# A change to a kernel

A Trainium2 kernel in raw Bass. Each change is traced through the code before it is run; then its result is given, and at the end why.

## The inputs

The reference program's inputs, by name, type and shape:

~~~text
x: float32 [4, 256, 256]
ctx_1024: float32 [4, 256, 128]
L0_attn_wq: float32 [512, 256]
L0_attn_wk: float32 [128, 256]
L0_attn_wv: float32 [64, 256]
L0_attn_wo: float32 [256, 256]
L0_attn_lambda_q1: float32 [8]
L0_attn_lambda_k1: float32 [8]
L0_attn_lambda_q2: float32 [8]
L0_attn_lambda_k2: float32 [8]
L0_xattn_Wq: float32 [128, 128]
L0_xattn_bq: float32 [128]
L0_xattn_Wk: float32 [128, 128]
L0_xattn_bk: float32 [128]
L0_ffn_norm1_w: float32 [256]
L0_ffn_norm2_w: float32 [256]
L0_ffn_wq: float32 [256, 2048]
L0_ffn_wk: float32 [256, 512]
L0_ffn_wv: float32 [256, 512]
L0_ffn_wo: float32 [2048, 256]
L0_ffn_gate_w: float32 [256, 8]
L0_ffn_w1: float32 [8, 256, 512]
L0_ffn_w3: float32 [8, 256, 512]
L0_ffn_w2: float32 [8, 512, 256]
~~~

## The kernel

This version passes the check below. Parts that the changes do not touch are left out, as marked.

~~~python
from contextlib import ExitStack
import math
import numpy as np
import concourse.bass as bass
from concourse import mybir
P = 128
B, T, D = 4, 256, 256
TT, DT = T // P, D // P
H1, G1, HD1 = 32, 8, 8
REP1 = H1 // G1
PTN = 5
SLOT = 64
# ... lines 13 to 17 left out
NTOK = B * T
NT = NTOK // P
LAMBDA_INIT = 0.8 - 0.6 * math.exp(-0.3 * 12)
# ... lines 21 to 24 left out
AX = mybir.AxisListType
# ... lines 26 to 29 left out
class Ring:
    def __init__(self, filled, emptied, uses):
        self.filled, self.emptied, self.half = filled, emptied, uses // 2
    def wait_empty(self, eng, b, u):
        eng.wait_ge(self.emptied[u % 2], b * self.half + u // 2 + 1)
    def wait_filled(self, eng, b, u):
        eng.wait_ge(self.filled[u % 2], b * self.half + u // 2 + 1)
    def wait_emptied(self, eng, b, u):
        eng.wait_ge(self.emptied[u % 2], b * self.half + u // 2 + 2)
S_PROJ, S_KT, S_QT, S_MAX, S_QT2, S_EXP, S_USES = 0, 2, 4, 8, 32, 36, 60
A_NAMES = ["q2", "k2", "energy"]
for _g in range(G1):
    A_NAMES += [("pv", _g)] + ([("turn_o", _g - 1)] if _g else [])
A_NAMES += [("turn_o", G1 - 1), "turn_att1", "wo1", "turn_att2", "turn_x1", "x_m"]
A_USE = {name: n for n, name in enumerate(A_NAMES)}
K_NAMES = ["turn_n1", ("v3", 0), ("v3", 1)] + [("p3", c) for c in range((G3 + H3) // 2)]
for _c in range(H3 // 2 + 2):
    K_NAMES += [("pv3", _c - 2)] if _c > 1 else []
    K_NAMES += [("s3", 2 * _c), ("s3", 2 * _c + 1)] if _c < H3 // 2 else []
# ... lines 49 to 54 stand in the diff
    order = [(FRONT, "ctx", 0), (BACK, "n1", 0), (FRONT, "max", 0), (BACK, "n1 scale", 0), (FRONT, "max", 1), (FRONT, "max", 2),
             (FRONT, "energy", 0), (FRONT, "exp2", 0)]
    projections = [("t1", 0), ("v3", 0), ("v3", 1)] + [("p3", c) for c in range((G3 + H3) // 2)]
    maxima = list(range(3, 24))
    while projections:
        order += [(BACK, *projections.pop(0))]
        order += [(FRONT, "max", maxima.pop(0)) for _ in range(min(2, len(maxima)))]
        if not maxima and (FRONT, "packmax", 0) not in order:
            order += [(FRONT, "packmax", 0)]
    order += [(FRONT, "qt2", 0), (FRONT, "qt2", 1)]
    for g in range(G1 + 1):
        order += [(FRONT, "sTa", g)] if g < G1 else []
        order += [(BACK, "pv3", g - 2)] if g > 1 else []
        order += [(BACK, "s3", g), (BACK, "e3", g), (FRONT, "sTb", g)] if g < G1 else []
        order += [(FRONT, "pv", g - 1)] if g else []
# ... lines 70 to 72 left out
    order += [(HEAD, "proj", 0), (BACK, "pv3", G1 - 1), (FRONT, "ot", G1 - 1), (BACK, "wo3", 0), (FRONT, "at", 0), (HEAD, "pack", 0), (BACK, "wo3", 1),
              (FRONT, "wo", 0), (HEAD, "kt", 0), (FRONT, "a2t", 0), (BACK, "wo3", 2), (HEAD, "pack", 1), (FRONT, "x1t", 0),
              (BACK, "wo3", 3), (FRONT, "xm", 0), (HEAD, "kt", 1), (BACK, "n2", 0), (HEAD, "qt", 0), (BACK, "t2", 0),
# ... lines 76 to 79 left out
def decoder_kernel(nc, x, xT, ctxT, w1qkv, w1o, lam, w2q, w2k, b2, nw, w3q, w3k, w3v, w3o, gate,
                   e1, e3, e2, rope1, rope3, out, dbg=None):
    ctx = ExitStack()
    with ctx:
        def sb(name, shape, dt=F32):
            return ctx.enter_context(nc.sbuf_tensor(name, shape, dt))
# ... lines 86 to 91 left out
        def sem(name):
            return ctx.enter_context(nc.semaphore(name))
        psS = ctx.enter_context(nc.psum_tensor("psS", [P, 2, 1024], F32))
        psA = ctx.enter_context(nc.psum_tensor("psA", [P, 2, 512], F32))
        psK = ctx.enter_context(nc.psum_tensor("psK", [P, 2, 512], F32))
        ident = sb("ident", [P, P])
        identb = sb("identb", [P, P], BF16)
        maskb = sb("maskb", [P, P], BF16)
# ... lines 100 to 116 left out
        ew, el, eh, w3, wo3, QK3 = room(
            [("ew", [P, 2, 3072])],
            [("el", [P, 2, 3072], F32R), ("eh", [P, 2, 3072], F32R)],
            [("w3", [P, DT, (H3 + 2 * G3) * HD3]), ("wo3", [P, H3, D]), ("QK3", [P, G3 + H3, T])])
# ... lines 121 to 144 left out
        x2 = sb("x2", [P, TT, D])
# ... lines 146 to 154 left out
        x2b = sb("x2b", [P, TT, D])
        xnb = sb("xnb", [P, TT, D])
# ... lines 157 to 164 left out
        mx3 = sb("mx3", [P, 2, 4])
        sm3 = sb("sm3", [P, 2, 4])
        rc3 = sb("rc3", [P, 2, 4])
        P3 = sb("P3", [P, 2, 2, 384])
        PT3 = sb("PT3", [P, 2, 384])
        O3 = QK3[:, G3:G3 + H3, :]
        n2T_dram = nc.dram_tensor("n2T_dram", (B, P, DT, T), F32, kind="Internal").ap()
        acc_dram = nc.dram_tensor("acc_dram", (B, P, TT, D), F32, kind="Internal").ap()
# ... lines 173 to 204 left out
        S = Ring([sem(f"S_filled{i}") for i in range(2)], [sem(f"S_emptied{i}") for i in range(2)], S_USES)
        A = Ring([sem(f"A_filled{i}") for i in range(2)], [sem(f"A_emptied{i}") for i in range(2)], len(A_NAMES))
        K = Ring([sem(f"K_filled{i}") for i in range(2)], [sem(f"K_emptied{i}") for i in range(2)], len(K_NAMES))
# ... lines 208 to 235 left out
        max3 = sem("max3")
# ... lines 237 to 259 left out
        psT = psS[:, :, :].bitcast(BF16)
        block = ctx.enter_context(nc.Block())
        @block.sync
        def _(sp):
            sp.dma_start(wqkv1[:], w1qkv.rearrange("(k p) n -> p k n", p=P)).then_inc(ld_w1, 16)
            sp.dma_start(rope1s[:], rope1.rearrange("(t p) c d -> p t c d", p=P)).then_inc(ld_w1, 16)
            def load_xT(b):
                sp.dma_start(xTs[:], xT[bass.ds(b, 1), :, :].rearrange("o (k p) t -> p (o k) t", p=P)).then_inc(ld_xT, 16)
            def load_ctx(b):
                sp.dma_start(cTs[:], ctxT[bass.ds(b, 1), :, :].rearrange("o p t -> p (o t)")).then_inc(ld_c, 16)
            def load_x(b):
                sp.dma_start(xs[:], x[bass.ds(b, 1), :, :].rearrange("o (k p) d -> p (o k) d", p=P)).then_inc(ld_x, 16)
            def load_next(b):
                for t in range(TT):
                    S.wait_emptied(sp, b - 1, S_PROJ + t)
                load_xT(b)
                A.wait_emptied(sp, b - 1, A_USE["k2"])
                load_ctx(b)
                A.wait_emptied(sp, b - 1, A_USE["wo1"])
                load_x(b)
# ... lines 280 to 286 stand in the diff
            sp.dma_start(wq2[:], w2q).then_inc(ld_w2, 16)
            sp.dma_start(wk2[:], w2k).then_inc(ld_w2, 16)
            sp.dma_start(b2s[:], b2).then_inc(ld_w2, 16)
            sp.dma_start(nws[:], nw).then_inc(ld_small, 16)
            sp.dma_start(lams[:], lam.partition_broadcast(P)).then_inc(ld_small, 16)
            load_x(0)
            sp.dma_start(wo1[:], w1o.rearrange("(k p) n -> p k n", p=P)).then_inc(ld_w1o, 16)
            sp.dma_start(rope3s[:], rope3).then_inc(ld_w3v, 16)
            sp.dma_start(wv3, w3v.rearrange("(k p) n -> p k n", p=P)).then_inc(ld_w3v, 16)
            sp.dma_start(wk3, w3k.rearrange("(k p) n -> p k n", p=P)).then_inc(ld_w3k, 16)
            sp.dma_start(wq3, w3q.rearrange("(k p) n -> p k n", p=P)).then_inc(ld_w3q, 16)
            sp.dma_start(wo3[:], w3o.rearrange("(k p) n -> p k n", p=P)).then_inc(ld_w3o, 16)
            sp.dma_start(gates[:], gate.rearrange("(k p) n -> p k n", p=P)).then_inc(ld_gate, 16)
            load_next(1)
            with sp.Fori(0, B - 2) as b:
                load_next(b + 2)
                spill(b)
            spill(B - 2)
            def load_expert(e, i):
                for w, lo, k in ((e1, 0, DT), (e3, 1024, DT), (e2, 2048, FT)):
                    sp.dma_start(ew[:, i, lo:lo + 1024].rearrange("p (k f) -> p k f", k=k),
                                 w[bass.ds(e, 1), :, :].rearrange("o (k p) f -> p (o k) f", p=P)).then_inc(ld_e[i], 16)
            A.wait_emptied(sp, B - 1, A_USE["x_m"])
            sp.wait_ge(spilled, 1 + 32 * (B - 1))
            for b in range(B - 1):
# ... lines 312 to 318 stand in the diff
                for i in range(2):
                    sp.wait_ge(Y_filled[1], ep * NT + (i - 1) * NT // 2)
                    load_expert(ep * 2 + i, i)
            for t in range(NT):
                sp.wait_ge(fin_ready, t + 1)
                sp.dma_start(out.rearrange("b (t p) d -> p (b t) d", p=P)[:, t, :], acc[:, t, :]).then_inc(stored, 16)
            sp.wait_ge(stored, 16 * NT)
        @block.tensor
        def _(pe):
            mm = pe.matmul
            def project1(b):
                pe.wait_ge(ld_xT, b * 16 + 16)
                for t in range(TT):
                    S.wait_empty(pe, b, S_PROJ + t)
                    for lo, n in ((0, 512), (512, 192)):
                        for k in range(DT):
                            last = mm(psS[:, t, lo:lo + n], xTs[:, k, t * P:(t + 1) * P], wqkv1[:, k, lo:lo + n],
                                      start=(k == 0), stop=(k == DT - 1))
                    last.then_inc(S.filled[t], 1)
            def queries2(b):
                pe.wait_ge(ld_c, b * 16 + 16)
                for name, w in (("q2", wq2), ("k2", wk2)):
                    u = A_USE[name]
                    A.wait_empty(pe, b, u)
                    mm(psA[:, u % 2, 0:T], w[:], cTs[:], start=True, stop=True).then_inc(A.filled[u % 2], 1)
            def energy2(b):
# ... lines 345 to 347 left out
                for n in range(TT):
                    last = mm(psA[:, u % 2, n * T:(n + 1) * T], q2T[:, 0, n * P:(n + 1) * P], q2T[:, 1, :], start=True, stop=True)
                last.then_inc(A.filled[u % 2], 1)
            def turn(b, u, src):
                S.wait_empty(pe, b, u)
                for j in range(16):
                    last = pe.transpose(psT[:, u % 2, j * P:(j + 1) * P], src(j), identb[:])
                last.then_inc(S.filled[u % 2], 1)
# ... lines 356 to 361 left out
            def max_scores(b, n):
                if n == 0:
                    for u in (S_MAX - 2, S_MAX - 1):
                        S.wait_emptied(pe, b, u)
# ... lines 366 to 368 left out
                S.wait_empty(pe, b, u)
                for j in range(j0, j0 + pairs):
                    w = 2 * keys
                    o = psS[:, u % 2, (j - j0) * w:(j - j0 + 1) * w].rearrange("p (a k) -> p a k", a=2)
                    g = (j * 2) // REP1
                    mm(o, QT[:, s * 16 + j, t * P:(t + 1) * P], KT[:, s * G1 + g, :, 0:keys],
                       start=(j - j0) * w % 512 == 0, stop=True, skip_group_check=True)
                    last = mm(o[:, :, keys - P:keys], identb[:], maskb[:].unsqueeze(1).broadcast_to([P, 2, P]),
                              start=False, stop=True, skip_group_check=True)
                last.then_inc(S.filled[u % 2], 1)
            mask2 = maskTb[:].unsqueeze(1).broadcast_to([P, 2, P])
            def scoresT(b, g):
                if g == 0:
                    for u in (S_QT2 + 2, S_QT2 + 3):
                        S.wait_emptied(pe, b, u)
                u = S_EXP + 3 * g
                for s in range(2):
                    S.wait_empty(pe, b, u + s)
                    for a in range(2):
                        o = psS[:, (u + s) % 2, a * 512:(a + 1) * 512].rearrange("p (j q) -> p j q", q=T)
                        mm(o, KT[:, s * G1 + g, a, 0:P], QT[:, s * 16 + 2 * g:s * 16 + 2 * g + 2, :], start=True, stop=True)
                        last = mm(o[:, :, 0:P], identb[:], mask2, start=False, stop=True, skip_group_check=True)
                    last.then_inc(S.filled[(u + s) % 2], 1)
            def scoresT_second(b, g):
                u = S_EXP + 3 * g + 2
                S.wait_empty(pe, b, u)
                for s in range(2):
                    for a in range(2):
                        o = psS[:, u % 2, s * 512 + a * T:s * 512 + (a + 1) * T]
                        mm(o, KT[:, s * G1 + g, a, P:T], QT[:, s * 16 + 2 * g:s * 16 + 2 * g + 2, P:T], start=True, stop=False)
                        last = mm(o, identb[:], mask2, start=False, stop=True)
                last.then_inc(S.filled[u % 2], 1)
            def values1(b, g):
# ... lines 402 to 404 left out
                for c in (1, 2):
                    S.wait_emptied(pe, b, S_EXP + 3 * g + c)
                for j in range(4):
                    s, a = j // 2, j % 2
                    mm(o[32 * j:32 * j + 32, :], Vx[:, 0, g, :], PT[:, (3 * g + s) % PTN, a * 512:(a + 1) * 512], start=True, stop=True)
                for j in range(4):
                    s, a = j // 2, j % 2
                    last = mm(o[32 * j:32 * j + 32, :].rearrange("p (j q) -> p j q", j=2)[:, :, P:T], Vx[:, 1, g, :],
                              PT[:, (3 * g + 2) % PTN, s * 512 + a * T:s * 512 + (a + 1) * T].rearrange("p (j q) -> p j q", j=2),
                              start=False, stop=True, skip_group_check=True)
                last.then_inc(A.filled[u % 2], 1)
            def turn_o(b, g):
# ... lines 417 to 421 left out
                last.then_inc(A.filled[u % 2], 1)
            def turn4(ring, ps, b, u, src):
                ring.wait_empty(pe, b, u)
                for k in range(DT):
                    for t in range(TT):
                        last = pe.transpose(ps[:, u % 2, k * T + t * P:k * T + (t + 1) * P], src[:, t, k * P:(k + 1) * P], ident[:])
                last.then_inc(ring.filled[u % 2], 1)
            def rows(b, u, rhs):
                A.wait_empty(pe, b, u)
                for t in range(TT):
                    for k in range(DT):
                        last = mm(psA[:, u % 2, t * D:(t + 1) * D], tT[:, k, t * P:(t + 1) * P], rhs[:, k, :],
                                  start=(k == 0), stop=(k == DT - 1))
                last.then_inc(A.filled[u % 2], 1)
            def front(b, step, n):
# ... lines 437 to 459 left out
                elif step == "at":
                    pe.wait_ge(attn1, b + 1)
                    turn4(A, psA, b, A_USE["turn_att1"], att1)
                elif step == "wo":
                    A.wait_emptied(pe, b, A_USE["turn_att1"])
                    rows(b, A_USE["wo1"], wo1)
                elif step == "a2t":
                    pe.wait_ge(att2_ready, b + 1)
                    turn4(A, psA, b, A_USE["turn_att2"], att2)
                elif step == "x1t":
                    pe.wait_ge(x1_ready, b + 1)
                    turn4(A, psA, b, A_USE["turn_x1"], x1)
                elif step == "xm":
                    A.wait_emptied(pe, b, A_USE["turn_att2"])
# ... lines 474 to 487 stand in the diff
                    w, n = (wk3, h) if h < G3 else (wq3, h - G3)
                    for k in range(DT):
                        last = mm(psK[:, u % 2, a * T:(a + 1) * T], w[:, k, n * P:(n + 1) * P], nT[:, k, :],
                                  start=(k == 0), stop=(k == DT - 1))
# ... lines 492 to 520 stand in the diff
                    o = psK[:, u % 2, a * T:(a + 1) * T]
                    mm(o, V3[:, 0, g * P:(g + 1) * P], PT3[:, a, 0:T], start=True, stop=True)
                    last = mm(o[:, P:T], V3[:, 1, g * P:(g + 1) * P], PT3[:, a, T:384], start=False, stop=True,
                              skip_group_check=True)
                last.then_inc(K.filled[u % 2], 1)
            def out3(b, n):
# ... lines 527 to 534 stand in the diff
                    last = mm(psK[:, u % 2, 0:D], O3[:, h, t * P:(t + 1) * P], wo3[:, h, :],
                              start=(h == 0), stop=(h == H3 - 1))
                if half:
                    last.then_inc(K.filled[u % 2], 1)
# ... lines 539 to 545 stand in the diff
                    heads3_project(b, n)
                elif step == "s3":
                    scores3(b, n)
                elif step == "pt3":
                    turn_p(b, n)
                elif step == "pv3":
                    values3(b, n)
                elif step == "wo3":
# ... lines 554 to 560 stand in the diff
                        back(b, step, n)
                    else:
                        front(b + 1 + which, step, n)
            pe.wait_ge(consts_made, 1)
            pe.wait_ge(ld_w1, 32)
            pe.wait_ge(ld_w2, 48)
            for which, step, n in [(0, *x[1:]) for x in ORDER if x[0] == HEAD] + [x for x in ORDER if x[0] != BACK]:
                if step == "wo":
                    pe.wait_ge(ld_w1o, 16)
                front(which, step, n)
            for weights, count in ((ld_w3v, 32), (ld_w3k, 16), (ld_w3q, 16), (ld_w3o, 16)):
                pe.wait_ge(weights, count)
            with pe.Fori(0, B - 2) as b:
                one_pass(b, ORDER)
            one_pass(B - 2, [x for x in ORDER if x[0] != HEAD])
# ... lines 576 to 583 stand in the diff
                              start=(k == 0), stop=(k == DT - 1))
            last.then_inc(lg_filled, 1)
            def product3(o, pairs):
                for n, (lh, ll, rh, rl) in enumerate(pairs):
                    mm(o, lh, rl, start=(n == 0), stop=False)
                    mm(o, ll, rh, start=False, stop=False)
                    last = mm(o, lh, rh, start=False, stop=(n == len(pairs) - 1))
                return last
            pe.wait_ge(n2_split, 2)
            with pe.Fori(0, E // 2) as ep:
                for i in range(2):
                    pe.wait_ge(w_split, ep * 2 + i + 1)
                    for f in range(FT):
                        for c in range(2):
                            pe.wait_ge(U_read[c], ep * 8 + 4 * i + f + 1)
                            pe.wait_ge(hid_ready[c], ep * 8 + 4 * i + f + 1)
                            for w, half, filled in ((0, slice(0, 512), U_filled), (1, slice(512, 1024), W_filled)):
                                product3(psS[:, c, half],
                                         [(ehs[i][w][:, k, f * P:(f + 1) * P], els[i][w][:, k, f * P:(f + 1) * P],
                                           n2h[:, k, c * 512:(c + 1) * 512], n2l[:, k, c * 512:(c + 1) * 512]) for k in range(DT)])\
                                    .then_inc(filled[c], 1)
# ... lines 605 to 612 left out
        def _(dve):
# ... lines 614 to 616 left out
            def link(ins):
                ins.then_inc(vec_step, 1)
                n_[0] += 1
                dve.wait_ge(vec_step, base[0] + n_[0])
            def rope1_products(b, t):
                if t:
                    dve.wait_ge(low1, b * TT + t)
                S.wait_filled(dve, b, S_PROJ + t)
                qk = psS[:, t, 0:640].rearrange("p (h d) -> p h d", d=HD1)
# ... lines 626 to 631 left out
                v.tensor_copy(Vx[:, t, :, 0:HD1], psS[:, t, 640:704].rearrange("p (g d) -> p g d", d=HD1)).then_inc(S.emptied[t], 1)
            def pack(b, t):
                v.memset(qpack[:, t, :, 48:51], 0.0)
                if t:
                    S.wait_filled(dve, b, S_KT)
                for parts, src, done in (((0, 3), hib, high1), ((3, 2), midb, mid1), ((5, 1), lob, low1)):
                    dve.wait_ge(done, b * TT + t + 1)
                    lo, k = parts
                    v.tensor_copy(qpack[:, t, :, lo * 8:(lo + k) * 8].rearrange("p h (c d) -> p h c d", c=k),
# ... lines 641 to 647 left out
            def evac_k(b, t):
                u = S_KT + t
                S.wait_filled(dve, b, u)
                src = psT[:, u % 2, :].rearrange("p (j q) -> p j q", q=P)
                v.tensor_copy(KT[0:64, :, 0, t * P:(t + 1) * P], src[0:64])
                v.tensor_copy(KT[64:128, :, 1, t * P:(t + 1) * P], src[64:128]).then_inc(S.emptied[u % 2], 1)
            def evac_q(b, u0, t):
                u = u0 + 2 * t
                S.wait_filled(dve, b, u)
                v.tensor_copy(QT[:, 0:16, t * P:(t + 1) * P],
                              psT[:, u % 2, :].rearrange("p (j q) -> p j q", q=P)).then_inc(S.emptied[u % 2], 1)
            def maxima1(b, n):
                u = S_MAX + n
                s, t, j0, pairs = MAX_STEPS[n]
                S.wait_filled(dve, b, u)
                v.tensor_reduce(negm[:, t, s * H1 + 2 * j0:s * H1 + 2 * (j0 + pairs)],
                                psS[:, u % 2, :].rearrange("p (h k) -> p h k", h=2 * pairs),
                                AX.X, ALU.max, negate=True).then_inc(S.emptied[u % 2], 1)
            def pack_maxima(b):
                S.wait_emptied(dve, b, S_MAX + 23)
# ... lines 668 to 673 left out
            def qk2_evacuate(b):
                for i, name in enumerate(("q2", "k2")):
                    u = A_USE[name]
                    A.wait_filled(dve, b, u)
                    v.tensor_scalar(q2T[:, i, :], psA[:, u % 2, 0:T], b2s[:, i:i + 1], None, ALU.add).then_inc(A.emptied[u % 2], 1)
            def energy_max(b):
                u = A_USE["energy"]
                A.wait_filled(dve, b, u)
                v.tensor_reduce(mx2[:], psA[:, u % 2, :].rearrange("p (n m) -> p n m", n=TT), AX.X, ALU.max, negate=True)\
# ... lines 683 to 687 left out
            def normalise1(b, g):
# ... lines 689 to 695 left out
                v.tensor_tensor(on1[:, i], o[:, :, :, 0:HD1], rs1[:, i].unsqueeze(3).broadcast_to([P, 4, 4, HD1]),
                                ALU.mult).then_inc(A.emptied[u % 2], 1)
# ... lines 698 to 704 left out
            def evac4(b, name, dst):
                u = A_USE[name]
                A.wait_filled(dve, b, u)
                v.tensor_copy(dst[:].rearrange("p k t -> p (k t)"), psA[:, u % 2, :]).then_inc(A.emptied[u % 2], 1)
            def layer_norm(b, name, res, dst, nth):
                u = A_USE[name]
                A.wait_filled(dve, b, u)
                v.tensor_tensor(dst[:], psA[:, u % 2, :].rearrange("p (t d) -> p t d", t=TT), res[:], ALU.add)\
                    .then_inc(A.emptied[u % 2], 1)
                A.wait_emptied(dve, b, u)
                for t in range(TT):
                    ins = v.bn_stats(bst[:, t, :], dst[:, t, :])
                link(ins)
                v.memset(idle_v[:], 0.0)
                for t in range(TT):
                    ins = v.bn_aggr(mv[:, t, :], bst[:, t, :])
                link(ins)
# ... lines 722 to 726 left out
            def front(b, step, n):
# ... lines 728 to 757 left out
                    evac4(b, "turn_att2", q2T)
                elif step == "x1t":
                    evac4(b, "turn_x1", tT)
                elif step == "xm":
                    dve.wait_ge(x2_read, b + 1)
                    layer_norm(b, "x_m", x1, x2, 1)
            def rms_norm(b, src, nth):
                for t in range(TT):
                    ins = v.tensor_tensor_reduce(xnb[:, t, :], src[:, t, :], src[:, t, :], 1.0, 0.0, ALU.mult, ALU.add,
                                                 sqb[:, t:t + 1])
                link(ins)
                v.tensor_scalar(varb[:], sqb[:], 1.0 / D, EPS, ALU.mult, ALU.add).then_inc(varb_ready, 1)
            def rms_scale(b, src, nth):
                dve.wait_ge(rstdb_ready, b * 2 + nth + 1)
                for t in range(TT):
# ... lines 773 to 785 stand in the diff
                dve.wait_ge(swapped3, b * 10 + c + 1)
# ... lines 787 to 803 stand in the diff
                    turned_scaled(b, "turn_n1", 0, nT)
                elif step == "p3":
                    rope3_products(b, n)
# ... lines 807 to 818 stand in the diff
                    rms_scale(b, hb, 1)
                elif step == "t2":
                    turned_scaled(b, "turn_n2", 1, nT if final is None else n2T[:, :, final * T:(final + 1) * T])
            def one_pass(b, order):
                for which, step, n in order:
                    if which == BACK:
                        back(b, step, n)
                    else:
                        front(b + 1 + which, step, n)
            for start in (*S.emptied, *A.emptied, *K.emptied, *U_read, *hid_ready, *h_ready, *Y_added, summed3, x2_read, spilled):
                dve.sem_inc(start, 1)
            v.memset(KT[:], 0.0)
            v.memset(qpack[:], 0.0)
            v.memset(kpack[:], 0.0)
            v.memset(Vx[:], 0.0)
# ... lines 834 to 837 left out
            v.tensor_reduce(lamd[:], lamp[:], AX.X, ALU.add).then_inc(lam_dots, 1)
# ... lines 839 to 841 left out
            for a in range(2):
                ins = v.tensor_scalar(fac[:, 1, a:a + 1], lamd[:, 0:1], LAMBDA_INIT, 1.0 - LAMBDA_INIT, ALU.add, ALU.mult)
            link(ins)
# ... lines 845 to 850 left out
            for whole in (True, False):
                n_[0] = 0
                if whole:
                    with dve.Fori(0, B - 2) as b:
                        base[0] = b * VEC_STEPS + first
                        one_pass(b, ORDER)
                else:
                    base[0] = (B - 2) * VEC_STEPS + first
                    one_pass(B - 2, [x for x in ORDER if x[0] != HEAD])
                assert n_[0] == VEC_STEPS, n_[0]
            base[0] = (B - 1) * VEC_STEPS + first
            n_[0] = 0
            for which, step, n in ORDER:
                if which == BACK:
                    back(B - 1, step, n, final=B - 1)
# ... lines 866 to 870 left out
            link(v.tensor_copy(lg[:].rearrange("p t e -> p (t e)"), psK[:, 0, 0:NT * E]))
            for t in range(NT):
                ins = v.max(top[:, t, :], lg[:, t, :])
            link(ins)
            v.tensor_tensor(pr[:, 0, :], top[:, :, 1], top[:, :, 0], ALU.subtract).then_inc(top_diff, 1)
            for t in range(NT):
                ins = v.max_index(tix[:, t, :], top[:, t, :], lg[:, t, :])
            link(ins)
# ... lines 879 to 888 left out
            dve.wait_ge(ld_acc, 16 * (B - 1))
# ... lines 890 to 893 left out
            with dve.Fori(0, E // 2) as ep:
                for i in range(2):
                    for n in range(2 * FT):
# ... lines 897 to 900 left out
                        v.tensor_tensor(hid[:, c, :], sil[:, c, :], psS[:, c, 512:1024], ALU.mult).then_inc(hid_ready[c], 1)
# ... lines 902 to 911 left out
            for t in range(NT):
                ins = v.bn_stats(bstF[:, t, :], acc[:, t, :])
            link(ins)
            for t in range(NT):
                ins = v.bn_aggr(mvF[:, t, :], bstF[:, t, :])
            link(ins)
# ... lines 918 to 923 left out
        def _(act):
            a_ = nc.scalar
            def exp2(b):
                u = A_USE["energy"]
                act.wait_ge(att2_max, b + 1)
                for n in range(TT):
                    ins = a_.activation(att2[:, n, :], psA[:, u % 2, n * T:(n + 1) * T], ACT.Exp, bias=mx2[:, n:n + 1],
                                        accum_out=sm2[:, n:n + 1])
                ins.then_inc(A.emptied[u % 2], 1)
            def high_parts(b, t):
# ... lines 934 to 936 left out
                a_.copy(hib[:], rt1[:]).then_inc(high1, 1)
                act.wait_ge(rest1, b * TT + t + 1)
                a_.copy(midb[:], rt1[:]).then_inc(mid1, 1)
            def exp1(b, g, uses):
                for c in uses:
# ... lines 942 to 945 left out
                    S.wait_filled(act, b, u)
                    a_.activation(PT[:, (3 * g + c) % PTN, :], psS[:, u % 2, :], ACT.Exp, scale=HD1 ** -0.5).then_inc(S.emptied[u % 2], 1)
            def evac_q(b, u0, t):
                u = u0 + 2 * t + 1
                S.wait_filled(act, b, u)
                a_.copy(QT[:, 16:32, t * P:(t + 1) * P], psT[:, u % 2, :].rearrange("p (j q) -> p j q", q=P)).then_inc(S.emptied[u % 2], 1)
            def evac_o(b, g):
# ... lines 953 to 956 left out
                a_.copy(OT[:, g % 2, :], psA[:, u % 2, :]).then_inc(A.emptied[u % 2], 1)
            def front(b, step, n):
                if step == "exp2":
                    exp2(b)
                elif step == "pack":
                    high_parts(b, n)
                elif step == "sTa":
                    exp1(b, n, (0, 1))
                elif step == "sTb":
                    exp1(b, n, (2,))
                elif step == "qt":
                    evac_q(b, S_QT, n)
                elif step == "qt2":
                    evac_q(b, S_QT2, n)
# ... lines 971 to 981 stand in the diff
                q = psK[:, u % 2, :].rearrange("p (a t) -> p a t", a=2)
                a_.copy(rb[0:64, i], q[64:128])
                a_.copy(rb[64:128, i], q[0:64]).then_inc(swapped3, 1)
            def exp3(b, c):
# ... lines 986 to 1007 stand in the diff
                if step == "v3":
                    evac_v3(b, n)
                elif step == "p3":
                    swap3(b, n)
                elif step == "e3":
                    exp3(b, n)
                elif step == "pt3":
                    evac_p(b, 2 * n)
                    evac_p(b, 2 * n + 1)
                elif step == "pv3":
                    evac_o3(b, n)
            def one_pass(b, order):
                for which, step, n in order:
                    if which == BACK:
                        back(b, step, n)
                    else:
                        front(b + 1 + which, step, n)
            act.wait_ge(consts_made, 1)
            act.wait_ge(lam_dots, 1)
            a_.activation(lame[:], lamd[:], ACT.Exp).then_inc(lam_exp, 1)
            for which, step, n in [(0, *x[1:]) for x in ORDER if x[0] == HEAD] + [x for x in ORDER if x[0] != BACK]:
                front(which, step, n)
            with act.Fori(0, B - 2) as b:
                one_pass(b, ORDER)
            one_pass(B - 2, [x for x in ORDER if x[0] != HEAD])
            one_pass(B - 1, [x for x in ORDER if x[0] == BACK])
# ... lines 1034 to 1044 stand in the diff
            def high_part(ep, i, f, c):
                act.wait_ge(hid_ready[c], ep * 8 + 4 * i + f + 2)
                a_.copy(hTh[:, f, c * 512:(c + 1) * 512], hid[:, c, :]).then_inc(hid_high[c], 1)
            def expert(ep, i, more):
                for n in range(2 * FT):
                    f, c = n // 2, n % 2
                    act.wait_ge(U_filled[c], ep * 8 + 4 * i + f + 1)
                    act.wait_ge(hid_ready[c], ep * 8 + 4 * i + f + 1)
                    a_.activation(sil[:, c, :], psS[:, c, 0:512], ACT.Silu).then_inc(U_read[c], 1)
                    if n:
                        high_part(ep, i, (n - 1) // 2, (n - 1) % 2)
                high_part(ep, i, FT - 1, 1)
                if more:
                    high_weights(ep + i, 1 - i)
            with act.Fori(0, E // 2 - 1) as ep:
# ... lines 1060 to 1064 left out
        def _(pool):
            p_ = nc.gpsimd
            p_.memset(ident[:], 0.0)
            p_.memset(maskb[:], 0.0)
# ... lines 1069 to 1075 left out
            p_.affine_select(out=maskb[:], in_=maskb[:], compare_op=ALU.is_ge, fill=NEG, base=0,
# ... lines 1077 to 1081 left out
            p_.tensor_copy(identb[:], ident[:]).then_inc(consts_made, 1)
# ... lines 1083 to 1086 left out
                p_.tensor_tensor(rt1[:], rt1[:], hib[:], ALU.subtract).then_inc(rest1, 1)
                pool.wait_ge(mid1, b * TT + t + 1)
                p_.tensor_tensor(lob[:], rt1[:], midb[:], ALU.subtract).then_inc(low1, 1)
            def front(b, step, n):
                if step == "pack":
                    split1(b, n)
                elif step in ("wo", "xm"):
                    pool.wait_ge(var_ready, b * 2 + (step == "xm") + 1)
                    p_.tensor_tensor(rstd[:], var[:], neghalf[:], ALU.pow).then_inc(rstd_ready, 1)
            def back(b, step, n):
                if step in ("n1", "n2"):
                    pool.wait_ge(varb_ready, b * 2 + (step == "n2") + 1)
                    p_.tensor_tensor(rstdb[:], varb[:], neghalf[:], ALU.pow).then_inc(rstdb_ready, 1)
                elif step == "p3":
                    i = n % 2
# ... lines 1102 to 1114 stand in the diff
                    p_.tensor_tensor(P3[:, i, :, P:384], P3[:, i, :, P:384], rc3[:, i, 2:4].unsqueeze(2).broadcast_to([P, 2, T]),
                                     ALU.mult).then_inc(norm3, 1)
            def one_pass(b, order):
                for which, step, n in order:
                    if which == BACK:
                        back(b, step, n)
                    else:
                        front(b + 1 + which, step, n)
            for which, step, n in [(0, *x[1:]) for x in ORDER if x[0] == HEAD] + [x for x in ORDER if x[0] != BACK]:
                front(which, step, n)
            with pool.Fori(0, B - 2) as b:
                one_pass(b, ORDER)
            one_pass(B - 2, [x for x in ORDER if x[0] != HEAD])
            one_pass(B - 1, [x for x in ORDER if x[0] == BACK])
            def low_weights(e, i):
# ... lines 1130 to 1137 left out
def kernel(**inputs):
# ... lines 1139 to 1151 left out
    s3 = _np.sin(a3)
    rope3 = (_np.stack([_np.tile(_np.cos(a3), (2, 1)), _np.concatenate([-s3, s3], 0)], 1) * HD3 ** -0.25).astype(f32)
# ... lines 1154 to 1175 left out
    args.append(nc.dram_tensor("out_0", (B, T, D), _mybir.dt.float32, kind="ExternalOutput").ap())
# ... lines 1177 to 1179 left out
~~~

## The check

Each version is built for the chip and then run in the instruction-level simulator with its race detector on. The run must end, and the outputs must be finite and agree with the reference within bounds. A version can fail by a data race, a semaphore race, a deadlock, NaN or inf, wrong values, a read of memory that it has not written, or a refusal by the build. The simulator fills memory that was never written with NaN and refuses most reads of bytes that still belong to an earlier tile. The race detector takes semaphore waits and drains, with what follows from them, as order. Queue order serves between TensorE's matmuls and transposes, except in the row-tile case below; on another engine it does not order a compute instruction's write after an earlier compute instruction's read, whatever the distance. It also counts as data races, when nothing orders them, two engines on one PSUM bank and 32-partition quadrant, reads included; two matmuls from different row tiles of one tiling mode into one bank and quadrant; and two Pool instructions in which different Q7 cores both read or both write the same 16 partitions, the cores being counted from each operand's start partition. A wait on an engine's compute instruction covers its earlier compute instructions. Most reads of SBUF or PSUM bytes last written under another tensor's name are refused, padding included.

## Change 1, to the kernel above

~~~diff
--- before.py
+++ after.py
@@ -49,6 +49,11 @@
     K_NAMES += [("turn_p", 2 * _c - 2), ("turn_p", 2 * _c - 1)] if 0 < _c <= H3 // 2 else []
 K_NAMES += [("wo3", 0), ("wo3", 1), "turn_n2"]
 K_USE = {name: n for n, name in enumerate(K_NAMES)}
+K_LAST = {name: n for n, name in enumerate(name for name in K_NAMES if name[0] != "s3")}
+def is_last(b):
+    return isinstance(b, int) and b == B - 1
+def k_use(b):
+    return K_LAST if is_last(b) else K_USE
 assert len(A_NAMES) % 2 == 0 and len(K_NAMES) % 2 == 0
 FRONT, HEAD, BACK = 0, 1, 2
 def pass_order():
@@ -280,7 +285,7 @@
             def spill(b):
                 sp.wait_ge(acc_ready, b + 1)
                 sp.dma_start(acc_dram[bass.ds(b, 1), :, :, :].rearrange("o p t d -> p (o t) d"), x2b[:]).then_inc(spilled, 16)
-                K.wait_emptied(sp, b, K_USE["turn_n2"])
+                K.wait_emptied(sp, b, k_use(b)["turn_n2"])
                 sp.dma_start(n2T_dram[bass.ds(b, 1), :, :, :].rearrange("o p k t -> p (o k) t"), nT[:]).then_inc(spilled, 16)
             load_xT(0)
             load_ctx(0)
@@ -312,7 +317,7 @@
                 sp.dma_start(n2T[:, :, b * T:(b + 1) * T], n2T_dram[b, :, :, :]).then_inc(ld_n2T, 16)
                 sp.dma_start(acc[:, b * TT:(b + 1) * TT, :], acc_dram[b, :, :, :]).then_inc(ld_acc, 16)
             for c in (8, 9):
-                K.wait_emptied(sp, B - 1, K_USE["p3", c])
+                K.wait_emptied(sp, B - 1, k_use(B - 1)["p3", c])
             load_expert(0, 0)
             load_expert(1, 1)
             with sp.Fori(1, E // 2) as ep:
@@ -474,14 +479,14 @@
                     A.wait_emptied(pe, b, A_USE["turn_x1"])
                     rows(b, A_USE["x_m"], q2T)
             def values3_project(b, t):
-                u = K_USE["v3", t]
-                K.wait_emptied(pe, b, K_USE["turn_n1"])
+                u = k_use(b)["v3", t]
+                K.wait_emptied(pe, b, k_use(b)["turn_n1"])
                 K.wait_empty(pe, b, u)
                 for k in range(DT):
                     last = mm(psK[:, u % 2, :], nT[:, k, t * P:(t + 1) * P], wv3[:, k, :], start=(k == 0), stop=(k == DT - 1))
                 last.then_inc(K.filled[u % 2], 1)
             def heads3_project(b, c):
-                u = K_USE["p3", c]
+                u = k_use(b)["p3", c]
                 K.wait_empty(pe, b, u)
                 for a in range(2):
                     h = 2 * c + a
@@ -492,29 +497,38 @@
                 last.then_inc(K.filled[u % 2], 1)
             def scores3(b, c):
                 pe.wait_ge(summed3, b * 10 + 4 + c)
+                if is_last(b):
+                    S.wait_empty(pe, B, c)
                 for a in range(2):
                     h = 2 * c + a
-                    u = K_USE["s3", h]
-                    K.wait_empty(pe, b, u)
+                    if is_last(b):
+                        o = psS[:, c % 2, a * 512:a * 512 + 384]
+                    else:
+                        u = k_use(b)["s3", h]
+                        K.wait_empty(pe, b, u)
+                        o = psK[:, u % 2, 0:384]
                     q, k = QK3[:, G3 + h, :], QK3[:, h // REP3, :]
-                    o = psK[:, u % 2, 0:384]
                     mm(o[:, 0:P], q[:, 0:P], k[:, 0:P], start=True, stop=False)
                     mm(o[:, 0:P], identb[:], maskb[:], start=False, stop=True)
                     mm(o[:, P:384], q[:, P:T], k[:, :], start=True, stop=True)
-                    mm(o[:, T:384], identb[:], maskb[:], start=False, stop=True, skip_group_check=True).then_inc(K.filled[u % 2], 1)
+                    last = mm(o[:, T:384], identb[:], maskb[:], start=False, stop=True, skip_group_check=True)
+                    if not is_last(b):
+                        last.then_inc(K.filled[u % 2], 1)
+                if is_last(b):
+                    last.then_inc(S.filled[c % 2], 1)
             def turn_p(b, c):
                 pe.wait_ge(norm3, b * 8 + c + 1)
                 for a in range(2):
-                    u = K_USE["turn_p", 2 * c + a]
+                    u = k_use(b)["turn_p", 2 * c + a]
                     K.wait_empty(pe, b, u)
                     src = P3[:, c % 2, a, :]
                     for lo in (0, P, T):
                         last = pe.transpose(psK[:, u % 2, lo:lo + P], src[:, lo:lo + P], ident[:])
                     last.then_inc(K.filled[u % 2], 1)
             def values3(b, c):
-                u = K_USE["pv3", c]
+                u = k_use(b)["pv3", c]
                 for a in range(2):
-                    K.wait_emptied(pe, b, K_USE["turn_p", 2 * c + a])
+                    K.wait_emptied(pe, b, k_use(b)["turn_p", 2 * c + a])
                 K.wait_empty(pe, b, u)
                 for a in range(2):
                     g = (2 * c + a) // REP3
@@ -527,8 +541,8 @@
                 t, half = n // 2, n % 2
                 if n == 0:
                     for c in (H3 // 2 - 2, H3 // 2 - 1):
-                        K.wait_emptied(pe, b, K_USE["pv3", c])
-                u = K_USE["wo3", t]
+                        K.wait_emptied(pe, b, k_use(b)["pv3", c])
+                u = k_use(b)["wo3", t]
                 if half == 0:
                     K.wait_empty(pe, b, u)
                 for h in range(half * H3 // 2, (half + 1) * H3 // 2):
@@ -539,7 +553,7 @@
             def back(b, step, n):
                 if step == "t1":
                     pe.wait_ge(xn_ready, 2 * b + 1)
-                    turn4(K, psK, b, K_USE["turn_n1"], xnb)
+                    turn4(K, psK, b, k_use(b)["turn_n1"], xnb)
                 elif step == "v3":
                     values3_project(b, n)
                 elif step == "p3":
@@ -554,7 +568,7 @@
                     out3(b, n)
                 elif step == "t2":
                     pe.wait_ge(xn_ready, 2 * b + 2)
-                    turn4(K, psK, b, K_USE["turn_n2"], xnb)
+                    turn4(K, psK, b, k_use(b)["turn_n2"], xnb)
             def one_pass(b, order):
                 for which, step, n in order:
                     if which == BACK:
@@ -576,8 +590,8 @@
             one_pass(B - 1, [x for x in ORDER if x[0] == BACK])
             pe.wait_ge(ld_n2T, 16 * (B - 1))
             pe.wait_ge(ld_gate, 16)
-            for u in (len(K_NAMES) - 2, len(K_NAMES) - 1):
-                K.wait_emptied(pe, B - 1, u)
+            for name in (("wo3", TT - 1), "turn_n2"):
+                K.wait_emptied(pe, B - 1, k_use(B - 1)[name])
             for t in range(NT):
                 for k in range(DT):
                     last = mm(psK[:, 0, t * E:(t + 1) * E], n2T[:, k, t * P:(t + 1) * P], gates[:, k, :],
@@ -773,13 +787,13 @@
                     last = v.tensor_scalar(xnb[:, t, :], src[:, t, :], rstdb[:, t:t + 1], None, ALU.mult)
                 last.then_inc(xn_ready, 1)
             def turned_scaled(b, name, w, dst):
-                u = K_USE[name]
+                u = k_use(b)[name]
                 K.wait_filled(dve, b, u)
                 for k in range(DT):
                     last = v.tensor_scalar(dst[:, k, :], psK[:, u % 2, k * T:(k + 1) * T], nws[:, w, k:k + 1], None, ALU.mult)
                 last.then_inc(K.emptied[u % 2], 1)
             def rope3_products(b, c):
-                u, i = K_USE["p3", c], c % 2
+                u, i = k_use(b)["p3", c], c % 2
                 K.wait_filled(dve, b, u)
                 if c >= 2:
                     dve.wait_ge(summed3, b * 10 + c)
@@ -787,17 +801,22 @@
                 v.tensor_tensor(ra[:, i], psK[:, u % 2, :].rearrange("p (a t) -> p a t", a=2),
                                 rope3s[:, 0, :].unsqueeze(1).broadcast_to([P, 2, T]), ALU.mult).then_inc(K.emptied[u % 2], 1)
             def maxima3(b, c):
-                for a in range(2):
-                    K.wait_filled(dve, b, K_USE["s3", 2 * c + a])
-                v.tensor_reduce(mx3[:, c % 2, 0:2], psK[:, :, 0:P], AX.X, ALU.max, negate=True)
-                v.tensor_reduce(mx3[:, c % 2, 2:4], psK[:, :, P:384], AX.X, ALU.max, negate=True).then_inc(max3, 1)
+                if is_last(b):
+                    S.wait_filled(dve, B, c)
+                    banks = psS[:, c % 2, :].rearrange("p (a k) -> p a k", a=2)
+                else:
+                    for a in range(2):
+                        K.wait_filled(dve, b, k_use(b)["s3", 2 * c + a])
+                    banks = psK
+                v.tensor_reduce(mx3[:, c % 2, 0:2], banks[:, :, 0:P], AX.X, ALU.max, negate=True)
+                v.tensor_reduce(mx3[:, c % 2, 2:4], banks[:, :, P:384], AX.X, ALU.max, negate=True).then_inc(max3, 1)
             def back(b, step, n, final=None):
                 if step == "n1":
                     dve.wait_ge(x2_ready, b + 1)
                     dve.wait_ge(spilled, b * 32 + 1)
+                    rms_norm(b, x2, 0)
                     v.tensor_copy(x2b[:], x2[:]).then_inc(x2_read, 1)
                     dve.wait_ge(x2_read, b + 2)
-                    rms_norm(b, x2b, 0)
                 elif step == "n1 scale":
                     rms_scale(b, x2b, 0)
                 elif step == "t1":
@@ -807,12 +826,12 @@
                 elif step == "s3":
                     maxima3(b, n)
                 elif step == "wo3" and n % 2:
-                    u = K_USE["wo3", n // 2]
+                    u = k_use(b)["wo3", n // 2]
                     K.wait_filled(dve, b, u)
                     v.tensor_tensor(hb[:, n // 2, :], psK[:, u % 2, 0:D], x2b[:, n // 2, :], ALU.add).then_inc(K.emptied[u % 2], 1)
                 elif step == "n2":
                     for t in range(TT):
-                        K.wait_emptied(dve, b, K_USE["wo3", t])
+                        K.wait_emptied(dve, b, k_use(b)["wo3", t])
                     rms_norm(b, hb, 1)
                     v.tensor_tensor(x2b[:] if final is None else acc[:, final * TT:(final + 1) * TT, :], hb[:], x2b[:], ALU.add)\
                         .then_inc(acc_ready, 1)
@@ -971,11 +990,11 @@
                 elif step == "pv":
                     evac_o(b, n)
             def evac_v3(b, t):
-                u = K_USE["v3", t]
+                u = k_use(b)["v3", t]
                 K.wait_filled(act, b, u)
                 a_.copy(V3[:, t, :], psK[:, u % 2, :]).then_inc(K.emptied[u % 2], 1)
             def swap3(b, c):
-                u, i = K_USE["p3", c], c % 2
+                u, i = k_use(b)["p3", c], c % 2
                 K.wait_filled(act, b, u)
                 if c >= 2:
                     act.wait_ge(summed3, b * 10 + c)
@@ -986,22 +1005,29 @@
                 i = c % 2
                 act.wait_ge(max3, b * 8 + c + 1)
                 if c >= 2:
-                    K.wait_filled(act, b, K_USE["turn_p", 2 * c - 3])
+                    K.wait_filled(act, b, k_use(b)["turn_p", 2 * c - 3])
                 for a in range(2):
-                    u = K_USE["s3", 2 * c + a]
+                    if is_last(b):
+                        bank, scores = a, psS[:, c % 2, a * 512:a * 512 + 384]
+                    else:
+                        bank = k_use(b)["s3", 2 * c + a] % 2
+                        scores = psK[:, bank, 0:384]
                     for t, (lo, hi) in enumerate(((0, P), (P, 384))):
-                        ins = a_.activation(P3[:, i, a, lo:hi], psK[:, u % 2, lo:hi], ACT.Exp,
-                                            bias=mx3[:, i, 2 * t + u % 2:2 * t + u % 2 + 1],
+                        ins = a_.activation(P3[:, i, a, lo:hi], scores[:, lo:hi], ACT.Exp,
+                                            bias=mx3[:, i, 2 * t + bank:2 * t + bank + 1],
                                             accum_out=sm3[:, i, 2 * t + a:2 * t + a + 1])
-                    ins.then_inc(K.emptied[u % 2], 1)
+                    if not is_last(b):
+                        ins.then_inc(K.emptied[bank], 1)
+                if is_last(b):
+                    ins.then_inc(S.emptied[c % 2], 1)
             def evac_p(b, h):
-                u = K_USE["turn_p", h]
+                u = k_use(b)["turn_p", h]
                 K.wait_filled(act, b, u)
                 if h >= 2:
-                    K.wait_filled(act, b, K_USE["pv3", h // 2 - 1])
+                    K.wait_filled(act, b, k_use(b)["pv3", h // 2 - 1])
                 a_.copy(PT3[:, h % 2, :], psK[:, u % 2, 0:384]).then_inc(K.emptied[u % 2], 1)
             def evac_o3(b, c):
-                u = K_USE["pv3", c]
+                u = k_use(b)["pv3", c]
                 K.wait_filled(act, b, u)
                 a_.copy(O3[:, 2 * c:2 * c + 2, :], psK[:, u % 2, :].rearrange("p (a t) -> p a t", a=2)).then_inc(K.emptied[u % 2], 1)
             def back(b, step, n):
@@ -1034,11 +1060,11 @@
             def high_weights(ep, i):
                 act.wait_ge(ld_e[i], ep * 48 + 48)
                 a_.copy(eh[:, i, :], ew[:, i, :]).then_inc(w_high, 1)
-            K.wait_filled(act, B - 1, K_USE["wo3", TT - 1])
+            K.wait_filled(act, B - 1, k_use(B - 1)["wo3", TT - 1])
             high_weights(0, 0)
             act.wait_ge(ld_n2T, 16 * (B - 1))
             a_.copy(n2h[:, :, 0:NTOK - T], n2T[:, :, 0:NTOK - T]).then_inc(n2_high, 1)
-            K.wait_emptied(act, B - 1, K_USE["turn_n2"])
+            K.wait_emptied(act, B - 1, k_use(B - 1)["turn_n2"])
             a_.copy(n2h[:, :, NTOK - T:NTOK], n2T[:, :, NTOK - T:NTOK]).then_inc(n2_high, 1)
             act.wait_ge(top_diff, 1)
             a_.activation(pr[:, 1, :], pr[:, 0, :], ACT.Exp).then_inc(top_exp, 1)
@@ -1102,13 +1128,16 @@
                     pool.wait_ge(swapped3, b * 10 + n + 1)
                     p_.tensor_tensor(rb[:, i], rb[:, i], rope3s[:, 1, :].unsqueeze(1).broadcast_to([P, 2, T]), ALU.mult)\
                         .then_inc(sined3, 1)
-                    K.wait_emptied(pool, b, K_USE["p3", n])
+                    K.wait_emptied(pool, b, k_use(b)["p3", n])
                     pool.wait_ge(sined3, b * 10 + n + 1)
                     p_.tensor_tensor(QK3[:, 2 * n:2 * n + 2, :], ra[:, i], rb[:, i], ALU.add).then_inc(summed3, 1)
                 elif step == "e3":
                     i = n % 2
-                    for a in range(2):
-                        K.wait_emptied(pool, b, K_USE["s3", 2 * n + a])
+                    if is_last(b):
+                        S.wait_emptied(pool, B, n)
+                    else:
+                        for a in range(2):
+                            K.wait_emptied(pool, b, k_use(b)["s3", 2 * n + a])
                     p_.tensor_tensor(rc3[:, i, :], sm3[:, i, :], neg1[:], ALU.pow).then_inc(rec3, 1)
                     pool.wait_ge(rec3, b * 8 + n + 1)
                     p_.tensor_tensor(P3[:, i, :, 0:P], P3[:, i, :, 0:P], rc3[:, i, 0:2].unsqueeze(2).broadcast_to([P, 2, P]), ALU.mult)
~~~

### Trace

1. Hunks in order, facts only.
- Tables: `K_LAST` drops the `s3` names from `K_NAMES`; `k_use(b)` returns it when `b` is a Python int equal to B-1 = 3.
- sync: `spill` and the wait before `load_expert(0, 0)` index through `k_use`.
- tensor: all K uses go through `k_use`. `scores3` in the last pass writes `psS[:, c % 2, a * 512:a * 512 + 384]` and uses ring S with batch B. The gate's wait names `wo3` and `turn_n2`.
- vector: `maxima3` reads psS in the last pass. Step `n1` computes `rms_norm` from x2, before the copy to x2b.
- scalar: `exp3` reads psS in the last pass, biased by column `2 * t + bank`, with one S.emptied increment per c. Other uses go through `k_use`.
- gpsimd: `e3` waits on S in the last pass.

2. Which calls see the short table? Inside `Fori`, b is a loop value, so `isinstance(b, int)` fails and K_USE holds. `spill(B - 2)` and `one_pass(B - 2, ...)` have the int 2, which is not 3. The last pass is `one_pass(B - 1, ...)` on tensor, scalar and gpsimd, and `back(B - 1, step, n, final=B - 1)` on vector. All four select K_LAST in the same pass.

3. K numbering. From `b * 8` for e3 and `b * 10` for p3, H3 = 16 and G3 = 4. K_USE: turn_n1 0, v3 1 and 2, p3 3 to 12, s3 0,1 at 13,14, s3 2,3 at 15,16, turn_p 0,1 at 17,18, pv3 0 at 19, s3 4,5 at 20,21. The total is 13 + 16 + 16 + 8 + 3 = 56, so half = 28. The filter `name[0] != "s3"` compares one character for a plain string, so "turn_n1" stays. K_LAST: turn_p 0,1 at 13,14, pv3 0 at 15, turn_p 2,3 at 16,17, turn_n2 at 39. Removed names go in adjacent pairs, so every parity, hence bank, is kept.

4. Do K counts meet in the last pass? Three full passes give filled 84 and emptied 85 per bank. In the last pass `wait_empty` for turn_p 0 (u = 13, bank 1) asks 84 + 6 + 1 = 91, which is 85 plus the six bank-1 uses 1, 3, 5, 7, 9, 11. The last, turn_n2 at 39, asks filled 84 + 19 + 1 = 104, and 20 odd uses supply it. Later waits by name (gate, `high_weights`, `n2h`) use the same table. K.half stays 28, which matters only as the base 84. No later printed K use starts another batch. Lines 70 to 72, which place pt3, are left out; the two K lists have the same relative order.

5. S counts at batch B. Each front pass gives 30 per bank half and the start gives emptied 1, so after fronts 0 to 3 filled is 120 and emptied 121. `S.wait_empty(pe, B, c)`: c = 0 and 1 ask 121; c = 2 asks 122; c = 7 asks 124. `S.wait_filled(dve, B, c)`: c = 0 asks 121, c = 7 asks 124. `S.wait_emptied(pool, B, n)`: n = 0 asks 122, n = 7 asks 125. Each c increments filled once (`last.then_inc(S.filled[c % 2], 1)`) and emptied once. HEAD work for batch B does not exist, because the B-2 pass filters HEAD out; nothing else spends these counts. The 122 cannot be met by c = 2's increment first, as the tensor engine is gated on 122 itself.

6. PSUM banks in the last pass. c = 0 uses psS halves at 0 and 512 of slot 0, c = 1 those of slot 1: one 2 KiB bank per a, 384 columns each. Within a bank the order of the four matmuls is the old one: `o[:, P:384]` with start=True clears bits but, as the Trainium skill's PSUM page says, not data, so the finished 0:128 survives; mask matmuls then add at 128-wide columns whose bits are set. Does the vector engine collide with the writer? Filled is on the final matmul of a = 1, and matmuls complete in program order. Scalar reads follow max3, which sits on the second reduction. The next write to that slot, c + 2, waits on S.emptied. No two engines meet in a bank.

7. Is the bias column right? `banks` is `[P, 2, 512]`, indexed by a; mx3 columns 0:2 hold query tile 0 for a = 0,1 and 2:4 tile 1. `exp3` uses `2 * t + bank` with bank = a. In the ordinary branch bank = u % 2 as formerly, against psK's bank axis. Only columns 0:384 are read, all of them written.

8. Waits lost with the K uses of s3. mx3 slot c % 2 is rewritten at c + 2: vector waits for filled of c + 2, which the tensor engine issues after emptied of c, so `exp3(c)` has read it. sm3 and P3: `K.wait_filled(act, b, k_use(b)["turn_p", 2 * c - 3])` is the turn of head 2(c-2)+1, which came after norm3 for c-2. For c = 0 and 1 of the last pass, the previous pass's norm3 waits precede the new filled in the tensor queue, and a wait on that filled, which sits on a matmul, covers the tensor engine's earlier matmuls and transposes and the waits it had passed. O3 overwriting q heads waits for pv3 filled, issued after those scores.

9. Can it hang? Trace: s3 0, s3 1, pt3 0, then pv3 0, s3 2. s3 2 needs `exp3(0)`, which needs only max3. `exp3(2)` needs turn_p 1 filled, already issued by then. pt3 1 waits on norm3 for c = 1, which needs only `exp3(1)`. c = 7 repeats the pattern. No cycle.

10. Step n1. `dve.wait_ge(x2_ready, b + 1)` covers the new reads of x2. The reads precede the copy whose x2_read increment guards `dve.wait_ge(x2_read, b + 1)` before the next `layer_norm`; that wait covers the vector engine's earlier instructions. x2b is still written after `spilled` and waited on by x2_read `b + 2` before `rms_scale`. xnb's old reader, turn_n2 of b-1, was waited on at t2. sqb's old reader fed varb_ready, through gpsimd to rstdb_ready. The link count is unchanged, so VEC_STEPS holds. x2 equals x2b, so the values agree.

11. After the last pass the experts write psS through U_read and hid_ready, whose start values are 1. The final psS reader, `exp3(7)`, precedes norm3, on which the tensor engine waits in `turn_p` before it reaches the expert code. So psS is free without a ring wait.

12. Expert loads. `load_expert(0, 0)` waits p3 8 and 9 emptied: K_LAST 11 and 12, asking 84 + 5 + 2 = 91 and 84 + 6 + 2 = 92, which are the counts after those uses. The scalar engine waits wo3 filled before `high_weights`, after the last reads of QK3 and wo3. The `room` body is left out, but the waits mean the same events as formerly.

13. Weighing. No fault was found. The riskiest new access is the last pass's scores in psS, closed by `S.wait_empty(pe, B, c)` and the single `S.emptied` increment after a = 1. Remaining risk is a left-out line that still indexes K_USE in the last pass, which would hang. The forecast is a pass.

Verdict before the run: it passes the check (chance of passing: 88 in 100).

### Result

The version passed the check.

## Why change 1 passed

A near version deadlocked:

~~~text
DeadlockException: Deadlock detected!
simulate(): machine quiescent with 55 timeline(s) still parked — deadlock:
  core 0 I-3390: parked on SemWait { wait: SyncWait { sync_type: semaphore, id: 126, ant_name: Some("K_emptied1"), wait_mode: sem_ge_imm, wait_value: Some(105), wait_reg: None }, receive_overhead_ns: 29 }
  core 0 I-5169: parked on SemWait { wait: SyncWait { sync_type: semaphore, id: 124, ant_name: Some("K_filled1"), wait_mode: sem_ge_imm, wait_value: Some(112), wait_reg: None }, receive_overhead_ns: 7 }
[cut]
~~~

From that version to this one:

~~~diff
--- before.py
+++ after.py
@@ -788,5 +788,5 @@
                 last.then_inc(xn_ready, 1)
             def turned_scaled(b, name, w, dst):
-                u = K_USE[name]
+                u = k_use(b)[name]
                 K.wait_filled(dve, b, u)
                 for k in range(DT):
~~~

The easiest place to break is the numbering of ring K in the last pass. Without the `s3` uses, every engine must count that pass by `K_LAST`; a caller left on `K_USE` for a use after the first `s3` can wait for a count nobody supplies.

`turn_n2` shows it. `K_USE` puts it at 55, `K_LAST` at 39, both bank 1. Three full passes leave filled[1] at 84. The last pass adds 20, so it ends at 104. The passing `u = k_use(b)[name]` in `turned_scaled` asks 84 + 19 + 1 = 104, which the tensor engine's `turn4(K, psK, b, k_use(b)["turn_n2"], xnb)` supplies.

The near version's `u = K_USE[name]` asks 84 + 27 + 1 = 112: exactly the message's `K_filled1` wait, I-5169. Vector therefore never empties `turn_n2`. The other wait, `K_emptied1` at 105 = 84 + 19 + 2, is `wait_emptied` for use 39, likely the gate's or the scalar engine's before the last `n2h` copy; the message does not say which. `turn_n1` is 0 in both tables, so only `turn_n2` suffers.

The rule comes from the code: `wait_filled` is `b * self.half + u // 2 + 1`, and the dropped names go in adjacent pairs, so banks stay while counts shift. The psS side balances too: filled starts at 120, emptied at 121, and each c adds one. A chip run is not run.

The trace in hindsight. The forecast was right. Step 4 decided it: it asks 104 for `turn_n2` and finds 20 odd uses, the count the near version missed. Its recount holds, as do the S counts 121 to 125 in step 5 and the 91 and 92 in step 12.

Step 9 is loose, though right between engines, in "which needs only `exp3(1)`": norm3 also needs the gpsimd queue's own `pool.wait_ge(rec3, b * 8 + n + 1)` and its earlier e3. No cycle follows.

The result settles step 13's doubt: no line still indexing `K_USE` hangs the last pass. Step 2's claim that a `Fori` value fails `isinstance(b, int)` was a guess about the builder; the pass agrees with it. Steps 4 and 9 leaned on the left-out placement of pt3, step 12 on the left-out `room` body.

To carry over. When one pass of a ring drops some uses and gets its own index table, check that each wait and increment of that pass, on each engine, takes its index from that table, and recompute the last use's count against the increments supplied.
